# A change to a kernel

A Trainium2 kernel in raw Bass. Each change is traced through the code before it is run; then its result is given, and at the end why.

## The inputs

From the reference program:

~~~python
kernel_name = 'mk_gnn_preln_d4_gnn_r32_7aa908'
~~~

The reference program's inputs, by name, type and shape:

~~~text
x: float32 [1024, 128]
src: int32 [16384]
dst: int32 [16384]
edge_weight: float32 [16384]
L0_gnn_Wm1: float32 [256, 256]
L0_gnn_bm1: float32 [256]
L0_gnn_Wm2: float32 [256, 256]
L0_gnn_bm2: float32 [256]
L0_gnn_Wn1: float32 [512, 512]
L0_gnn_bn1: float32 [512]
L0_gnn_Wn2: float32 [512, 128]
L0_gnn_bn2: float32 [128]
L1_gnn_W0: float32 [128, 128]
L1_gnn_a_src0: float32 [4, 32]
L1_gnn_a_dst0: float32 [4, 32]
L1_gnn_b0: float32 [128]
L1_gnn_W1: float32 [128, 128]
L1_gnn_a_src1: float32 [4, 32]
L1_gnn_a_dst1: float32 [4, 32]
L1_gnn_b1: float32 [128]
L1_gnn_W2: float32 [128, 128]
L1_gnn_a_src2: float32 [4, 32]
L1_gnn_a_dst2: float32 [4, 32]
L1_gnn_b2: float32 [128]
L1_gnn_ln0_g: float32 [128]
L1_gnn_ln0_b: float32 [128]
L1_gnn_ln1_g: float32 [128]
L1_gnn_ln1_b: float32 [128]
L2_gnn_W: float32 [128, 128]
L2_gnn_b: float32 [128]
L3_gnn_W1: float32 [128, 128]
L3_gnn_b1: float32 [128]
L3_gnn_W2: float32 [128, 128]
L3_gnn_b2: float32 [128]
~~~

## The kernel

This version passes the check below. Parts that the changes do not touch are left out, as marked.

~~~python
from contextlib import ExitStack
import concourse.bass as bass
from concourse import mybir
from concourse.alu_op_type import AluOpType as ALU
P = 128
N, E, D = 1024, 16384, 128
NB = N // P
T = E // P
F2 = 2 * D
PAIR = 2 * P
NPAIR = E // PAIR + NB
NCH = 2 * NPAIR
NASK = NPAIR + 2
HEADS, C = 4, 32
CAP = 10
LN_EPS = 1e-5
SLOPE = 0.2
FRAC = 1.0 / 1024.0
FAR = -1e30
BANK = 512
fp32, bf16, fp16 = mybir.dt.float32, mybir.dt.bfloat16, mybir.dt.float16
i32, u32, i16 = mybir.dt.int32, mybir.dt.uint32, mybir.dt.int16
ACT = mybir.ActivationFunctionType
AX = mybir.AxisListType
class Chain:
    def __init__(self, eng, sem):
        self.eng, self.sem, self.count, self.base = eng, sem, 0, 0
    def __call__(self, ins):
        ins.then_inc(self.sem, 1)
        self.count += 1
        self.eng.wait_ge(self.sem, self.base + self.count)
def gnn_kernel(nc, I, out):
    ctx = ExitStack()
    with ctx:
        sems = {}
        def S(name):
            if name not in sems:
                sems[name] = ctx.enter_context(nc.semaphore(name))
            return sems[name]
        def sb(name, shape, dt=fp32):
            return ctx.enter_context(nc.sbuf_tensor(name, shape, dt))
        PS = ctx.enter_context(nc.psum_tensor("PS", [P, 8 * BANK], fp32))
        def bank(k, n=1):
            return PS[:, k * BANK:(k + n) * BANK]
        pid = sb("pid", [P, 1])
        iota = sb("iota", [P, NCH])
        early = sb("early", [P, 2, 2 * F2])
        iotaN = early[:, 0, :].bitcast(fp16)
        ident = sb("ident", [P, P])
        before = sb("before", [P, P])
        beforeb = sb("beforeb", [P, P], bf16)
        notbefb = sb("notbefb", [P, P], bf16)
        ones = sb("ones", [P, P])
        onesb = sb("onesb", [P, P], bf16)
        x = sb("x", [P, NB, D])
        srci = sb("srci", [P, T], i32)
# ... lines 57 to 78 left out
        BT = sb("BT", [P, NB, N])
        bflat = BT[:].rearrange("p b n -> p (b n)")
        PQ = bflat[:, NB * N // 2:NB * N].rearrange("p (b t f) -> p b t f", b=NB, t=2)
# ... lines 82 to 84 left out
        CT = sb("CT", [P, NB, N])
        cflat = CT[:].rearrange("p b n -> p (b n)")
        H = cflat[:, 0:N].rearrange("p (b t) -> p b t", b=NB)
# ... lines 88 to 100 left out
        RING = 4
        late = sb("late", [P, 2, 2 * F2])
        m2s = late[:, 0, :].rearrange("p (k f) -> p k f", k=2)
        OHlo = m2s[:].rearrange("p k f -> p (k f)").rearrange("p (r n) -> p r n", r=RING)
        KV = cflat[:, 3 * N:3 * N + RING * 2 * NCH].rearrange("p (r k c) -> p r k c", r=RING, k=2)
        tabs = sb("tabs", [P, 2 * NB + 1], i32)
        skey = sb("skey", [P, NCH], i32)
        sew = sb("sew", [P, 3, NCH])
        sew0 = sb("sew0", [P, NCH])
        sewv = sb("sewv", [P, NCH])
        sewb = sb("sewb", [P, NCH], bf16)
        ssrc = sb("ssrc", [P, NCH], i32)
        gidx = sb("gidx", [P, NASK, 4], i32)
        gsrc, sdst = gidx[:, 0:NPAIR, 0:2], gidx[:, 0:NPAIR, 2:4]
        paired = lambda t: t[:].rearrange("p (g k) -> p g k", k=2)
        srcl = sb("srcl", [P, NCH])
        dstf = sb("dstf", [P, NCH])
        valid = sb("valid", [P, NCH])
        rngp = sb("rngp", [P, 2, NCH])
        rngm = sb("rngm", [P, 2, NCH])
        rngf = sb("rngf", [P, 2, NPAIR])
        rngi = sb("rngi", [P, NPAIR], i32)
        nfrom = sb("nfrom", [P, NPAIR])
        stg = sb("stg", [P, 2, 4], u32)
        G = sb("G", [P, 2, 2, 2, F2])
        edge = sb("edge", [P, 2, 2 * F2])
        MS = edge[:, 0, :].rearrange("p (k f) -> p k f", k=2)
        m1T = edge[:, 1, :].rearrange("p (k e) -> p k e", k=4)
        hots = sb("hots", [P, N], bf16)
        OHs = hots[:, 0:PAIR].rearrange("p (k n) -> p k n", k=2)
        OHe = hots[:, PAIR:N].rearrange("p (k j n) -> p k j n", k=2, j=3)
        scratch = sb("scratch", [P, 2, PAIR])
        OHs32, prod = (scratch[:, i, :].rearrange("p (k n) -> p k n", k=2) for i in range(2))
        OHc = sb("OHc", [P, 2, P], fp16)
        OHd = sb("OHd", [P, 2, N + P], bf16)
        rank = sb("rank", [P, 2])
        keepv = sb("keepv", [P, 2])
        msum = sb("msum", [P, 2, N])
        sqj = sb("sqj", [P, D])
        cntf = sb("cntf", [P, N])
        zeros = hn[:].rearrange("p b f -> p (b f)").bitcast(bf16)
        Ptab = nc.dram_tensor("Ptab", [N, F2], fp32, kind="Internal").ap()
        Qtab = nc.dram_tensor("Qtab", [N, F2], fp32, kind="Internal").ap()
        Wn1 = G[:].rearrange("p s t k f -> p (s t k f)").rearrange("p (k n) -> p k n", k=4)
        Wn2 = late[:, 1, :].rearrange("p (k n) -> p k n", k=4)
        bn1 = sb("bn1", [P, 4])
        bn2 = sb("bn2", [P, D])
        catT = [msum[:, 0, :], msum[:, 1, :], hnT[:]]
        n1T = sb("n1T", [P, 4, N])
        SK = n1T[:].rearrange("p m n -> p (m n)").bitcast(bf16).rearrange("p (b n) -> p b n", b=NB)
# ... lines 151 to 155 left out
        EXT = D + 2 * HEADS
# ... lines 157 to 161 left out
        HX = sb("HX", [P, NB, HEADS, C + 1])
        AL = sb("AL", [P, NB, 2 * HEADS])
# ... lines 164 to 171 left out
        SKT = sb("SKT", [P, NB, N], bf16)
        RINGS = 3
        TT = [early[:].rearrange("p i f -> p (i f)"), late[:].rearrange("p i f -> p (i f)"),
              Ur[:].rearrange("p b f -> p (b f)")[:, 0:N]]
        Eb = [cntf[:], hnT[:], Wm[:].rearrange("p w k f -> p (w k f)")]
        EC = [G[:, i, :, :, :].rearrange("p t k f -> p (t k f)") for i in range(2)]\
# ... lines 178 to 180 left out
        UNITS = HEADS * NB
# ... lines 182 to 184 left out
        POOLED = sum(not on_dve(n) for n in range(UNITS))
        pooled = lambda n: sum(not on_dve(m) for m in range(n))
        held = lambda n: n - pooled(n)
        OT = OHd[:].rearrange("p k n -> p (k n)").bitcast(fp32)[0:C + 1, 0:N]
        Y = hn
# ... lines 190 to 193 left out
        HP = msum[:].rearrange("p i n -> p (i n)").bitcast(bf16)[:, 0:3 * NB * (D + 1)]\
# ... lines 195 to 242 left out
        def _(eng):
            g = nc.gpsimd
            g.iota(pid[:], pattern=[[0, 1]], base=0, channel_multiplier=1,
                   allow_small_or_imprecise_dtypes=True).then_inc(S("iotas"), 1)
            g.iota(iota[:], pattern=[[1, NCH]], base=0, channel_multiplier=0,
                   allow_small_or_imprecise_dtypes=True).then_inc(S("iotas"), 1)
            g.iota(iotaN[:], pattern=[[1, N]], base=0, channel_multiplier=0,
                   allow_small_or_imprecise_dtypes=True).then_inc(S("iotas"), 1)
            eng.wait_ge(S("hn_Tp"), 1)
# ... lines 252 to 256 left out
            def gather(i, s, first=False):
                if not first:
                    eng.wait_ge(S("msg_ready"), 2 * i - 1 + s)
                g.tensor_copy(stg[:, s, :], gidx[:, bass.ds(2 * i + s, 1), :].rearrange("p o k -> p (o k)"))\
                 .then_inc(S("stg_ready"), 1)
                eng.wait_ge(S("stg_ready"), 2 * i + s + 1)
                g.sem_inc(S("pairs_asked"), 1)
                for t, tab in ((0, Ptab), (1, Qtab)):
                    for k in range(2):
                        g.indirect_dma_start(
                            out=G[:, s, t, k, :], out_offset=None, in_=tab,
                            in_offset=bass.IndirectOffsetOnAxis(ap=stg[:, s, 2 * t + k:2 * t + k + 1], axis=0),
                        ).then_inc(S(f"slot{s}_landed"), 16)
            gather(0, 0, first=True)
            g.sem_inc(S("gathered"), 1)
            eng.wait_ge(S("spans_masked"), 1)
            g.partition_all_reduce(rngm[:].rearrange("p a c -> p (a c)"), rngp[:].rearrange("p a c -> p (a c)"),
                                   P, bass.bass_isa.ReduceOp.max).then_inc(S("spans_reduced"), 1)
            gather(0, 1, first=True)
            eng.wait_ge(S("slot0_landed"), 64)
# ... lines 277 to 298 left out
        def _(eng):
            a = nc.scalar
            def layernorm(k):
                eng.wait_ge(S(f"{k}_var"), 1)
                a.activation(sd[:], ve[:], ACT.Sqrt).then_inc(S(f"{k}_sd"), 1)
# ... lines 304 to 309 left out
            eng.wait_ge(S("ln0_Tp"), 1)
            a.activation(hT[:], bank(0, 2), ACT.Copy).then_inc(S("ln0_hT"), 1)
            for b in range(NB):
                eng.wait_ge(S("PQ_done"), b + 1)
                a.activation(PQ[:, b, :, :].rearrange("p t f -> p (t f)"), bank(2 + b % 2), ACT.Copy)\
                    .then_inc(S("PQ_ready"), 1)
            eng.wait_ge(S("norms_inverted"), 1)
            for b in range(NB):
                a.activation(hn[:, b, :], h[:, b, 0:D], ACT.Copy, scale=nrm[:, b:b + 1]).then_inc(S("hn_ready"), 1)
            eng.wait_ge(S("hn_Tp"), 1)
            a.activation(hnT[:], bank(0, 2), ACT.Copy).then_inc(S("hnT_ready"), 1)
            for b in range(NB):
                eng.wait_ge(S("sim_done"), b + 1)
                a.activation(Esim[:, b, :], bank(2 + b % 2), ACT.Exp).then_inc(S("esim_ready"), 1)
            for b in range(NB):
                eng.wait_ge(S("u_done"), b + 1)
                a.activation(Ur[:, b, :], bank(b % 2)[:, 0:D + 1], ACT.Copy).then_inc(S("u_ready"), 1)
            eng.wait_ge(S("WgT_done"), 1)
            a.activation(WgT[:].rearrange("p l f -> p (l f)"), bank(4), ACT.Copy).then_inc(S("WgT_ready"), 1)
            a.activation(Wx[:, :, 0:D], Wg[:, 0:3, :], ACT.Copy).then_inc(S("Wx_ready"), 1)
            eng.wait_ge(S("Wa_done"), 1)
            a.activation(Wx[:, :, D:EXT], bank(4)[:, 0:3 * 2 * HEADS].rearrange("p (l c) -> p l c", l=3), ACT.Copy)\
                .then_inc(S("Wx_ready"), 1)
            eng.wait_ge(S("tabs"), 1)
            eng.wait_ge(S("weights_split"), 1)
            eng.wait_ge(S("t_done"), 1)
            a.activation(m1T[:].rearrange("p k e -> p (k e)"), bank(6), ACT.Relu).then_inc(S("m1_ready"), 1)
            def scaled_onehots(g):
                for k in range(2):
                    for j in range(3):
                        a.activation(OHe[:, k, j, :], OHs[:, k, :], ACT.Copy, scale=sew[:, j, bass.ds(2 * g + k, 1)])
                eng.wait_ge(S("pair_done"), g + 1)
                a.activation(OHs32[:], OHs[:], ACT.Copy).then_inc(S("scaled_ready"), 1)
            with eng.Fori(0, NB) as b:
                g0 = eng.value_load(tabs[0:1, bass.ds(b, 1)], min_val=0, max_val=NPAIR - 2)
                end = eng.value_load(tabs[0:1, bass.ds(b + NB, 1)], min_val=1, max_val=NPAIR - 1)
                with eng.Fori(g0, end) as g:
                    eng.wait_ge(S("src_onehots"), g + 1)
                    eng.wait_ge(S("counts_added"), g + 1)
                    scaled_onehots(g)
                    eng.wait_ge(S("m2_done"), g + 1)
                    a.activation(m2s[:].rearrange("p k e -> p (k e)"), bank(7), ACT.Relu).then_inc(S("m2_ready"), 1)
                    eng.wait_ge(S("t_done"), g + 2)
                    a.activation(m1T[:].rearrange("p k e -> p (k e)"), bank(6), ACT.Relu).then_inc(S("m1_ready"), 1)
                eng.wait_ge(S("pair_done"), end + 1)
                a.activation(BT[:, bass.ds(b, 1), :].rearrange("p o n -> p (o n)"), bank(2, 2), ACT.Copy)\
                    .then_inc(S("weights_out"), 1)
                a.activation(msum[:, :, bass.ds(b * P, P)], bank(4)[:, 0:F2].rearrange("p (f n) -> p f n", f=2),
                             ACT.Copy)\
                    .then_inc(S("msum_out"), 1)
            for b in range(NB):
                eng.wait_ge(S("SKT_done"), b + 1)
                a.activation(SKT[:, :, b * P:(b + 1) * P],
                             bank(6 + b % 2).bitcast(bf16).rearrange("p (j n) -> p j n", j=NB), ACT.Copy,
                             scale=1.0 / FRAC).then_inc(S("SKT_ready"), 1)
            eng.wait_ge(S("catT_done"), 1)
            a.activation(catT[2], bank(4, 2), ACT.Copy).then_inc(S("catT_ready"), 1)
            eng.wait_ge(S("wn_loaded"), 16 * 7)
            eng.wait_ge(S("loops_added"), 1)
# ... lines 369 to 373 left out
            def transposed(k):
                eng.wait_ge(S(f"{k}_Tp"), 1)
                a.activation(hT[:], bank(0, 2), ACT.Copy).then_inc(S(f"{k}_hT"), 1)
            def to_gat(k, gain, shift):
                eng.wait_ge(S(f"{k}_scaled"), 1)
                for b in range(NB // 2, NB):
                    a.activation(h[:, b, 0:D], (x if k == "ln1" else Y)[:, b, :], ACT.Identity, bias=nmr[:, b:b + 1],
                                 scale=rstd[:, b:b + 1]).then_inc(S("normed_act"), 1)
                for half in range(2):
                    eng.wait_ge(S(f"{k}_Tp"), half + 1)
                    a.activation(hT[:, half * BANK:(half + 1) * BANK], bank(half), ACT.Relu, bias=shift, scale=gain)\
                        .then_inc(S(f"{k}_hT"), 1)
            layernorm("ln1")
            to_gat("ln1", 1.0, 0.0)
            for l in range(3):
                def distances(hd):
                    eng.wait_ge(S("gat_rowD_done"), HEADS * l + hd + 1)
                    a.activation(Crow[:, hd % 2, :], bank(Arow(hd), 2), ACT.Copy, scale=SLOPE - 1.0)\
                        .then_inc(S("gat_rowC"), 1)
                distances(0)
                eng.wait_ge(S("gat_ext_done"), l + 1)
                for i, nb in enumerate((3, 3, 2)):
                    ext = bank(4 + i)[:, 0:nb * EXT].rearrange("p (b c) -> p b c", c=EXT)
                    a.activation(AL[:, 3 * i:3 * i + nb, :], ext[:, :, D:EXT], ACT.Copy)
                    a.activation(HX[:, 3 * i:3 * i + nb, :, 0:C], ext[:, :, 0:D].rearrange("p b (h c) -> p b h c", c=C),
                                 ACT.Copy).then_inc(S("gat_ext"), 1)
                distances(1)
                def sums_out(hd):
                    if hd:
                        eng.wait_ge(S("sumsT"), (HEADS - 1) * l + hd)
                    eng.wait_ge(S("gat_pv_half"), HEADS * l + hd + 1)
                    a.activation(OT[:, 0:BANK], bank(0)[0:C + 1, :], ACT.Copy).then_inc(S("sums"), 1)
                    eng.wait_ge(S("gat_pv"), UNITS * l + NB * (hd + 1))
                    a.activation(OT[:, BANK:N], bank(1)[0:C + 1, :], ACT.Copy).then_inc(S("sums"), 1)
                def exponentials(n):
                    eng.wait_ge(S("gat_bounded"), POOLED * l + pooled(n) + 1)
                    a.activation(Eb[pooled(n) % RINGS], Eb[pooled(n) % RINGS], ACT.Exp, bias=1.0, scale=-1.0)\
                        .then_inc(S("gat_exp"), 1)
                for n in range(UNITS):
# ... lines 413 to 419 left out
                    else:
                        if pooled(n) >= RINGS:
                            eng.wait_ge(S("gat_ec"), POOLED * l + pooled(n) - RINGS + 1)
                        a.activation(Eb[pooled(n) % RINGS], TT[n % RINGS], ACT.Relu, bias=s2n[:, j, hd:hd + 1], scale=-1.0)\
                            .then_inc(S("gat_bounded"), 1)
                    if n and not on_dve(n - 1):
# ... lines 426 to 444 left out
        def _(eng):
            v = nc.vector
            link = Chain(eng, S("vector_chain"))
            def link_all(send):
                for b in range(NB):
                    last = send(b)
                link(last)
            def layernorm(k, src, dst, relu=True):
# ... lines 453 to 463 left out
                if relu:
                    v.tensor_scalar(dst[:, :, 0:D], dst[:, :, 0:D], 0.0, None, ALU.max).then_inc(S(f"{k}_h"), 1)
            def to_gat(k, src):
                link_all(lambda b: v.bn_aggr(bmv[:, b, :], bst[:, b, :]))
# ... lines 468 to 488 left out
            link(v.tensor_copy(blkf[:], blki[:]))
            link_all(lambda b: v.tensor_scalar(H[:, b, :], blkf[:], float(b), None, ALU.is_equal))
            link(v.tensor_tensor_scan(cs[:].rearrange("p b t -> p (b t)"), onesT[:],
                                      H[:].rearrange("p b t -> p (b t)"), 0.0, ALU.mult, ALU.add))
# ... lines 493 to 495 left out
            eng.wait_ge(S("iotas"), 3)
            v.tensor_scalar(ident[:], iota[:, 0:P], pid[:], None, ALU.is_equal)
            link(v.tensor_scalar(before[:], iota[:, 0:P], pid[:], None, ALU.is_gt))
            v.tensor_copy(beforeb[:], before[:])
            v.tensor_scalar(notbefb[:], iota[:, 0:P], pid[:], None, ALU.is_le)
            v.tensor_copy(identb[:], ident[:]).then_inc(S("consts"), 1)
# ... lines 502 to 513 left out
            eng.wait_ge(S("norms"), 1)
            link(v.tensor_scalar(nrm[:], nrm[:], 1e-12, None, ALU.max))
            v.reciprocal(nrm[:], nrm[:]).then_inc(S("norms_inverted"), 1)
            eng.wait_ge(S("wg_loaded"), 16 * 17)
# ... lines 518 to 525 left out
            link(v.tensor_copy(npf[:], npi[:]))
            link(v.tensor_scalar(npf[:], npf[:], 1.0, None, ALU.max))
            link(v.tensor_tensor_scan(pb[:], onesT[:, 0:NB], npf[:], 0.0, ALU.mult, ALU.add))
            link(v.tensor_copy(tabs[:, NB:2 * NB], pb[:]))
# ... lines 530 to 549 left out
            for t in range(T):
                u = t % RING
                if t >= RING:
                    eng.wait_ge(S("sort_free"), t - RING + 1)
                v.tensor_scalar(OHlo[:, u, :], iota[:, 0:P], lo[:, t:t + 1], None, ALU.is_equal)
                v.scalar_tensor_tensor(KV[:, u, :, :], iota[:].unsqueeze(1).to_broadcast([P, 2, NCH]), hi[:, t:t + 1],
                                       carried[:, :, t:t + 1].to_broadcast([P, 2, NCH]), ALU.is_equal, ALU.mult)\
                    .then_inc(S("sort_onehots"), 1)
            eng.wait_ge(S("sort_free"), T)
            link(v.tensor_scalar(sew0[:], bank(5)[:, 0:NCH], -1.0, None, ALU.add))
            link(v.tensor_copy(skey[:], sew0[:]))
            link(v.tensor_scalar(ssrc[:], skey[:], 10, None, ALU.arith_shift_right))
            v.tensor_scalar(sdst, paired(skey), N - 1, None, ALU.bitwise_and).then_inc(S("indices_ready"), 1)
            v.tensor_scalar(gsrc, paired(ssrc), 0, None, ALU.max).then_inc(S("indices_ready"), 1)
            v.tensor_copy(sewv[:], bank(5)[:, NCH:2 * NCH]).then_inc(S("sort_read"), 1)
            eng.wait_ge(S("indices_ready"), 2)
            v.tensor_scalar(valid[:], sew0[:], 0.0, None, ALU.is_ge)
            v.tensor_copy(paired(dstf), sdst)
            link(v.tensor_scalar(paired(skey), sdst, 7, None, ALU.arith_shift_right))
            link(v.tensor_copy(sew0[:], skey[:]))
            link(v.scalar_tensor_tensor(rngp[:, 1, :], sew0[:], 1.0, valid[:], ALU.add, ALU.mult))
            link(v.tensor_scalar(sew0[:], sew0[:], -1.0, float(NB), ALU.mult, ALU.add))
            v.tensor_tensor(rngp[:, 0, :], sew0[:], valid[:], ALU.mult).then_inc(S("spans_masked"), 1)
            link(v.tensor_scalar(ssrc[:], ssrc[:], P - 1, None, ALU.bitwise_and))
            link(v.tensor_copy(srcl[:], ssrc[:]))
            link(v.scalar_tensor_tensor(srcl[:], srcl[:], 1.0, valid[:], ALU.add, ALU.mult))
            link(v.tensor_scalar(srcl[:], srcl[:], -1.0, None, ALU.add))
            for k in range(2):
                last = v.tensor_scalar(OHs[:, k, :], iotaN[:, 0:P], srcl[:, k:k + 1], None, ALU.is_equal)
            last.then_inc(S("src_onehots"), 1)
            for k in range(2):
                v.tensor_scalar(OHd[:, k, 0:N], iotaN[:], dstf[:, k:k + 1], None, ALU.is_equal)
            eng.wait_ge(S("sort_read"), 1)
            for k in range(3):
                link(v.tensor_copy(sewb[:], sewv[:]))
                link(v.tensor_copy(sew[:, k, :], sewb[:]))
                if k < 2:
                    link(v.tensor_tensor(sewv[:], sewv[:], sew[:, k, :], ALU.subtract))
            v.tensor_copy(rank[:], sew[:, 0, 0:2]).then_inc(S("weights_split"), 1)
            eng.wait_ge(S("gathered"), 2)
            v.tensor_tensor(MS[:], G[:, 0, 0, :, :], G[:, 0, 1, :, :], ALU.add).then_inc(S("msg_ready"), 1)
            eng.wait_ge(S("spans_reduced"), 1)
            link(v.tensor_reduce(rngf[:], rngm[:].rearrange("p a (g k) -> p a g k", k=2), AX.X, ALU.max))
            link(v.tensor_scalar(rngf[:, 1, :], rngf[:, 1, :], 1.0, -1.0, ALU.max, ALU.add))
            link(v.tensor_scalar(rngf[:, 0, :], rngf[:, 0, :], -1.0, float(NB), ALU.mult, ALU.add))
            link(v.tensor_tensor(rngf[:, 0, :], rngf[:, 0, :], rngf[:, 1, :], ALU.min))
            link(v.tensor_tensor(rngf[:, 1, :], rngf[:, 1, :], rngf[:, 0, :], ALU.subtract))
            link(v.tensor_scalar(rngf[:, 1, :], rngf[:, 1, :], 2.0, None, ALU.add))
# ... lines 598 to 600 left out
            link(v.tensor_scalar(nfrom[:], rngf[:, 1, :], -2.0, float(NB), ALU.mult, ALU.add))
            link(v.tensor_tensor(nfrom[:], nfrom[:], rngf[:, 0, :], ALU.min))
            link(v.tensor_scalar(rngf[:, 1, :], rngf[:, 1, :], 2.0, -1.0, ALU.mult, ALU.add))
            link(v.tensor_tensor(rngf[:, 1, :], rngf[:, 1, :], nfrom[:], ALU.add))
            v.scalar_tensor_tensor(rngi[:], nfrom[:], float(NB), rngf[:, 1, :], ALU.mult, ALU.add)\
                .then_inc(S("spans"), 1)
            def message(g):
                slot = g & 1
                eng.wait_ge(S("gathered"), g + 2)
                eng.wait_ge(S("t_done"), g)
                v.tensor_tensor(MS[:].rearrange("p k f -> p (k f)"),
                                G[:, bass.ds(slot, 1), 0, :, :].rearrange("p o k f -> p (o k f)"),
                                G[:, bass.ds(slot, 1), 1, :, :].rearrange("p o k f -> p (o k f)"),
                                ALU.add).then_inc(S("msg_ready"), 1)
            eng.wait_ge(S("gathered"), 3)
            eng.wait_ge(S("t_done"), 1)
            v.tensor_tensor(MS[:], G[:, 1, 0, :, :], G[:, 1, 1, :, :], ALU.add).then_inc(S("msg_ready"), 1)
            with eng.Fori(0, NB) as b:
                g0 = eng.value_load(tabs[0:1, bass.ds(b, 1)], min_val=0, max_val=NPAIR - 2)
                end = eng.value_load(tabs[0:1, bass.ds(b + NB, 1)], min_val=1, max_val=NPAIR - 1)
                with eng.Fori(g0, end) as g:
                    eng.wait_ge(S("ranks_restarted"), b + 1)
                    eng.wait_ge(S("ranks_done"), g + 1)
                    for k in range(2):
                        last = v.tensor_tensor_reduce(prod[:, k, :], OHs[:, k, :], bank(5)[:, k * P:(k + 1) * P],
                                                      -FRAC, 1.0 + CAP * FRAC, ALU.mult, ALU.add, rank[:, k:k + 1])
                    last.then_inc(S("ranks_read"), 1)
                    eng.wait_ge(S("ranks_read"), g + 1)
                    v.tensor_scalar(keepv[:], rank[:], 1.0, 1.0 + FRAC, ALU.max, ALU.min).then_inc(S("keep_ready"), 1)
                    eng.wait_ge(S("keep_ready"), g + 1)
                    for k in range(2):
                        last = v.tensor_scalar(OHc[:, k, :], OHs[:, k, :], keepv[:, k:k + 1], None, ALU.mult)
                    last.then_inc(S("counts_ready"), 1)
                    message(g + 2)
                    eng.wait_ge(S("ranks_added"), g + 1)
                    eng.wait_ge(S("scaled_ready"), g + 1)
                    eng.wait_ge(S("counts_ready"), g + 1)
                    for k in range(2):
                        last = v.tensor_scalar(OHs[:, k, :], iotaN[:, 0:P], srcl[:, bass.ds(2 * g + 2 + k, 1)], None,
                                               ALU.is_equal)
                    last.then_inc(S("src_onehots"), 1)
                    eng.wait_ge(S("counts_added"), g + 2)
                    for k in range(2):
                        v.tensor_scalar(OHd[:, k, 0:N], iotaN[:], dstf[:, bass.ds(2 * g + 2 + k, 1)], None, ALU.is_equal)
                eng.wait_ge(S("pair_done"), end + 1)
                ct = CT[:, bass.ds(b, 1), :].rearrange("p o n -> p (o n)")
                whole = cntf[:, 0:N // 2].bitcast(i16)
                v.tensor_scalar(ct, bank(0, 2), 1.0, None, ALU.mult).then_inc(S("counts_out"), 1)
                eng.wait_ge(S("counts_out"), b + 1)
                v.tensor_scalar(whole, ct, 1.0, None, ALU.mult).then_inc(S("ct_out"), 1)
                eng.wait_ge(S("ct_out"), b + 1)
                v.tensor_tensor(SK[:, bass.ds(b, 1), :].rearrange("p o n -> p (o n)"), ct, whole, ALU.subtract)\
                    .then_inc(S("kept_out"), 1)
                eng.wait_ge(S("kept_out"), b + 1)
            link(v.reciprocal(rden[:], Ur[:, :, D]))
            link(v.tensor_scalar(rden[:], rden[:], -1.0, None, ALU.mult))
            eng.wait_ge(S("SKT_done"), 1)
# ... lines 658 to 661 left out
            link_all(lambda b: v.tensor_tensor(CT[:, b, b * P:(b + 1) * P], CT[:, b, b * P:(b + 1) * P], ident[:],
                                               ALU.add))
            v.tensor_copy(rank[:], rden[:, 0:2]).then_inc(S("loops_added"), 1)
            every = lambda ap: ap.unsqueeze(1).to_broadcast([P, NB, D])
            nodes = lambda k: bank(k, 2).rearrange("p (b f) -> p b f", f=D)
            eng.wait_ge(S("n2_done"), 1)
            link(v.tensor_tensor(Ur[:, :, 0:D], nodes(0), every(bn2[:]), ALU.add))
            link(v.scalar_tensor_tensor(x[:], Ur[:, :, 0:D], 0.0, x[:], ALU.max, ALU.add))
            link_all(lambda b: v.bn_stats(bst[:, b, :], x[:, b, :]))
            to_gat("ln1", x)
# ... lines 672 to 676 left out
            for l in range(3):
                def maxima(hd, blocks):
                    eng.wait_ge(S("gat_rowS_done"), HEADS * l + hd + 1)
                    for i in blocks:
                        n = NB * hd + i
                        if n >= 2:
                            eng.wait_ge(S("gat_smax"), UNITS * l + n - 1)
                        v.tensor_tensor_reduce(junk[n % 2], bank(Srow(hd), 2), mask[:, i, :], 1.0, 2 * FAR,
                                               ALU.add, ALU.max, Sx[:, i, hd:hd + 1]).then_inc(S("gat_smax"), 1)
                def columns(hd):
                    eng.wait_ge(S("gat_smax"), UNITS * l + NB * (hd + 1))
                    dcol = AL[:, :, HEADS + hd]
                    d8, below = (bank(Srow(hd))[:, i * NB:(i + 1) * NB] for i in range(2))
                    link(v.tensor_scalar(d8, dcol, 1.0 - SLOPE, None, ALU.mult))
                    link(v.scalar_tensor_tensor(below, Sx[:, :, hd], -SLOPE, d8, ALU.mult, ALU.add))
                    v.scalar_tensor_tensor(Aall[:, :, hd], Sx[:, :, hd], -1.0, below, ALU.mult, ALU.min)                        .then_inc(S("cols_ready"), 1)
                def divide(hd, half):
                    o = bank(Arow(hd) + (half.start * 2 // NB))[:, 0:NB * (C + 1)].rearrange("p (b c) -> p b c", c=C + 1)[:, half, :]
                    link(v.reciprocal(rden[:, half], o[:, :, C]))
                    return v.tensor_tensor(Y[:, half, hd * C:(hd + 1) * C], o[:, :, 0:C],
                                           rden[:, half].unsqueeze(2).to_broadcast([P, half.stop - half.start, C]),
                                           ALU.mult)
# ... lines 699 to 704 left out
                for n in range(UNITS):
# ... lines 706 to 713 left out
                    v.scalar_tensor_tensor(TT[n % RINGS], Crow[:, hd % 2, :], s8[:, j, hd:hd + 1], bank(Arow(hd), 2),
                                           ALU.max, ALU.add).then_inc(S("gat_tt"), 1)
                    if hd + 1 < HEADS and j < 6:
                        maxima(hd + 1, ((0,), (1, 2), (3,), (4, 5), (6,), (7,))[j])
                        if j == 5:
                            columns(hd + 1)
                    if on_dve(n - 1):
                        eng.wait_ge(S("gat_exp_dve"), (UNITS - POOLED) * l + held(n))
                        eng.wait_ge(S("gat_pv"), UNITS * l + n - RINGS)
                        v.scalar_tensor_tensor(EC[(n - 1) % RINGS], bank(6, 2), 2.0, CT[:, (n - 1) % NB, :],
                                               ALU.min, ALU.mult).then_inc(S("gat_ec_dve"), 1)
                    if hd and j == 3:
                        eng.wait_ge(S("sumsT"), (HEADS - 1) * l + hd)
# ... lines 727 to 729 left out
                v.scalar_tensor_tensor(EC[(UNITS - 1) % RINGS], bank(6, 2), 2.0, CT[:, NB - 1, :],
                                       ALU.min, ALU.mult).then_inc(S("gat_ec_dve"), 1)
                for i in range(2):
                    half = slice(i * NB // 2, (i + 1) * NB // 2)
# ... lines 734 to 745 left out
            for k in range(3):
                link(v.tensor_copy(HP[:, k, :, :], h[:] if k == 0 else Ur[:]))
                if k < 2:
                    link(v.tensor_tensor(Ur[:], h[:] if k == 0 else Ur[:], HP[:, k, :, :], ALU.subtract))
            v.tensor_copy(rank[:], rden[:, 0:2]).then_inc(S("HP_ready"), 1)
            eng.wait_ge(S("mean_done"), 1)
            link_all(lambda b: v.tensor_copy(cnt[:, b:b + 1],
# ... lines 753 to 775 left out
        def _(eng):
            t = nc.tensor
            def transpose_nodes(src, banks):
                for b in range(NB):
                    last = t.transpose(PS[:, banks * BANK + b * P:banks * BANK + (b + 1) * P], src[:, b, 0:D], ident[:])
                return last
# ... lines 782 to 796 left out
            def similar(b):
                other = N // 2 * (1 - b // (NB // 2))
                if b >= 2:
                    eng.wait_ge(S("esim_ready"), b - 1)
                t.matmul(bank(2 + b % 2), hnT[:, b * P:(b + 1) * P], hnT[:, other:other + N // 2],
                         start=True, stop=True).then_inc(S("sim_done"), 1)
            def matched(b):
                if b >= 2:
                    eng.wait_ge(S("u_ready"), b - 1)
                others = range(NB // 2, NB) if b < NB // 2 else range(NB // 2)
                for i, m in enumerate(others):
                    col = b % (NB // 2) * P
                    last = t.matmul(bank(b % 2)[:, 0:D + 1], Esim[:, m, col:col + P], h[:, m, :],
                                    start=(i == 0), stop=(i == NB // 2 - 1))
                last.then_inc(S("u_done"), 1)
            for i in range(T):
                eng.wait_ge(S("sort_onehots"), i + 1)
                t.matmul(bank(5)[:, 0:2 * NCH], OHlo[:, i % RING, :], KV[:, i % RING, :, :].rearrange("p k c -> p (k c)"),
                         start=(i == 0), stop=(i == T - 1)).then_inc(S("sort_free"), 1)
                if i == 8:
# ... lines 817 to 844 left out
                t.matmul(bank(k), zeros[:, 0:P], zeros[:, 0:BANK], start=True, stop=True)
            def transposes():
                for k in range(2):
                    for f in range(2):
                        last = t.transpose(bank(6)[:, (2 * f + k) * P:(2 * f + k + 1) * P],
                                           MS[:, k, f * P:(f + 1) * P], ident[:])
                last.then_inc(S("t_done"), 1)
            def second_layer(k):
                to = bank(7)[:, k * F2:(k + 1) * F2]
                t.matmul(to, onesb[:], bm2p[:], start=True, stop=False)
                t.matmul(to, m1T[:, k, :], Wm2[:, 0, :], start=False, stop=False)
                return t.matmul(to, m1T[:, 2 + k, :], Wm2[:, 1, :], start=False, stop=True)
            def ranks(pairs):
                for region, tri, k in pairs:
                    last = t.matmul(bank(5)[:, region * P:(region + 1) * P], tri[:], OHs[:, k, :],
                                    start=False, stop=False, skip_group_check=True)
                return last
            t.sem_inc(S("pair_done"), 1)
            t.sem_inc(S("ranks_done"), 1)
            t.sem_inc(S("counts_added"), 1)
            eng.wait_ge(S("bm2_parts"), 1)
            eng.wait_ge(S("msg_ready"), 1)
            transposes()
            eng.wait_ge(S("spans"), 1)
            with eng.Fori(0, NB) as b:
                g0 = eng.value_load(tabs[0:1, bass.ds(b, 1)], min_val=0, max_val=NPAIR - 2)
                end = eng.value_load(tabs[0:1, bass.ds(b + NB, 1)], min_val=1, max_val=NPAIR - 1)
                eng.wait_ge(S("src_onehots"), g0 + 1)
                ranks(((0, beforeb, 0), (1, onesb, 0), (1, beforeb, 1))).then_inc(S("ranks_restarted"), 1)
                with eng.Fori(g0, end) as g:
                    eng.wait_ge(S("m1_ready"), g + 1)
                    eng.wait_ge(S("msg_ready"), g + 2)
                    transposes()
                    second_layer(0)
                    second_layer(1).then_inc(S("m2_done"), 1)
                    eng.wait_ge(S("ranks_read"), g + 1)
                    ranks(((0, notbefb, 0), (0, onesb, 1), (1, notbefb, 1))).then_inc(S("ranks_added"), 1)
                    span = eng.value_load(rngi[0:1, bass.ds(g, 1)], min_val=1, max_val=NB * NB - 1)
                    eng.wait_ge(S("scaled_ready"), g + 1)
                    eng.wait_ge(S("counts_ready"), g + 1)
                    with eng.Fori(span >> 3, (span & 7) + 1, 2) as d:
                        for k in range(2):
                            for i in range(2):
                                at = d * P + i * P
                                dst = OHd[:, k, bass.ds(at, P)]
                                t.matmul(PS[:, bass.ds(at, P)], OHc[:, k, :], dst,
                                         start=False, stop=False, skip_group_check=True)
                                for j in range(3):
                                    t.matmul(PS[:, bass.ds(at + 2 * BANK, P)], OHe[:, k, j, :], dst,
                                             start=False, stop=False, skip_group_check=True)
                    eng.wait_ge(S("src_onehots"), g + 2)
                    ranks(((0, beforeb, 0),)).then_inc(S("counts_added"), 1)
                    ranks(((1, onesb, 0), (1, beforeb, 1))).then_inc(S("ranks_done"), 1)
                    eng.wait_ge(S("m2_ready"), g + 1)
                    for f in range(2):
                        for k in range(2):
                            last = t.matmul(bank(4)[:, f * P:(f + 1) * P], m2s[:, k, f * P:(f + 1) * P],
                                            OHs32[:, k, :],
                                            start=False, stop=False, skip_group_check=True)
                    last.then_inc(S("pair_done"), 1)
                eng.wait_ge(S("counts_out"), b + 1)
                eng.wait_ge(S("msum_out"), b + 1)
                for k in range(6):
                    t.matmul(bank(k), zeros[:, 0:P], zeros[:, 0:BANK], start=True, stop=True)
            eng.wait_ge(S("kept_out"), NB)
            for b in range(NB):
                if b >= 2:
                    eng.wait_ge(S("SKT_ready"), b - 1)
                for j in range(NB):
                    last = t.transpose(bank(6 + b % 2).bitcast(bf16)[:, j * P:(j + 1) * P],
                                       SK[:, b, j * P:(j + 1) * P], identb[:])
                last.then_inc(S("SKT_done"), 1)
            eng.wait_ge(S("u_final"), NB)
            transpose_nodes(hn, 4).then_inc(S("catT_done"), 1)
            eng.wait_ge(S("wn_loaded"), 16 * 7)
# ... lines 920 to 937 left out
            def normed(k, turn):
                for half in range(2):
                    for i in range(NB // 2):
                        b = half * NB // 2 + i
                        eng.wait_ge(S("normed_act" if half else "normed_dve"), turn * NB // 2 + i + 1)
                        last = t.transpose(PS[:, b * P:(b + 1) * P], h[:, b, 0:D], ident[:])
                    last.then_inc(S(f"{k}_Tp"), 1)
# ... lines 945 to 959 left out
                def row(to, col, half):
                    return t.matmul(bank(to + half), Wx[:, l, D + col:D + col + 1].to_broadcast([P, P]),
                                    hT[:, half * BANK:(half + 1) * BANK], start=True, stop=True)
                def sources(hd):
                    row(Srow(hd), hd, 0)
                    row(Srow(hd), hd, 1).then_inc(S("gat_rowS_done"), 1)
                def distances(hd):
                    row(Arow(hd), HEADS + hd, 0)
                    row(Arow(hd), HEADS + hd, 1).then_inc(S("gat_rowD_done"), 1)
                def rows(hd):
                    eng.wait_ge(S("cols_ready"), HEADS * l + hd + 1)
                    eng.wait_ge(S("gat_rowC"), HEADS * l + hd + 1)
                    for b in range(NB):
                        to = Arow(hd) * BANK + b * P
                        last = t.matmul(PS[:, to:to + P], Aall[:, b, hd:hd + 1].to_broadcast([P, P]), ident[:],
                                        start=True, stop=True)
                    last.then_inc(S("gat_rowA_done"), 1)
                def sums_transposed(hd, half):
                    to = bank(Arow(hd) + (half if hd == HEADS - 1 else 0))
                    for i in range(half * NB // 2, (half + 1) * NB // 2):
                        last = t.transpose(to[:, i * (C + 1):(i + 1) * (C + 1)], OT[:, i * P:(i + 1) * P],
                                           ident[0:C + 1, 0:C + 1])
                    return last
# ... lines 983 to 1060 left out
_INS = ["x", "src", "dst", "edge_weight", "L0_gnn_Wm1", "L0_gnn_bm1", "L0_gnn_Wm2", "L0_gnn_bm2", "L0_gnn_Wn1",
# ... lines 1062 to 1065 left out
def kernel(**inputs):
# ... lines 1067 to 1071 left out
    for name in _INS:
        a = np.ascontiguousarray(inputs[name])
        arrays[f"in_{name}"] = a
        aps[name] = nc.dram_tensor(f"in_{name}", a.shape, mybir.dt.from_np(a.dtype), kind="ExternalInput").ap()
    out = nc.dram_tensor("out_x", (N, D), fp32, kind="ExternalOutput").ap()
# ... lines 1077 to 1080 left out
~~~

## The check

Each version is built for the chip and then run in the instruction-level simulator with its race detector on. The run must end, and the outputs must be finite and agree with the reference within bounds. A version can fail by a data race, a semaphore race, a deadlock, NaN or inf, wrong values, a read of memory that it has not written, or a refusal by the build. The simulator fills memory that was never written with NaN and refuses most reads of bytes that still belong to an earlier tile.

## Change 1, to the kernel above

~~~diff
--- before.py
+++ after.py
@@ -113,7 +113,7 @@
         gidx = sb("gidx", [P, NASK, 4], i32)
         gsrc, sdst = gidx[:, 0:NPAIR, 0:2], gidx[:, 0:NPAIR, 2:4]
         paired = lambda t: t[:].rearrange("p (g k) -> p g k", k=2)
-        srcl = sb("srcl", [P, NCH])
+        srcl = sb("srcl", [P, NCH + 2])
         dstf = sb("dstf", [P, NCH])
         valid = sb("valid", [P, NCH])
         rngp = sb("rngp", [P, 2, NCH])
@@ -132,6 +132,7 @@
         scratch = sb("scratch", [P, 2, PAIR])
         OHs32, prod = (scratch[:, i, :].rearrange("p (k n) -> p k n", k=2) for i in range(2))
         OHc = sb("OHc", [P, 2, P], fp16)
+        OHa = sb("OHa", [P, 2, P], bf16)
         OHd = sb("OHd", [P, 2, N + P], bf16)
         rank = sb("rank", [P, 2])
         keepv = sb("keepv", [P, 2])
@@ -337,9 +338,11 @@
             def scaled_onehots(g):
                 for k in range(2):
                     for j in range(3):
-                        a.activation(OHe[:, k, j, :], OHs[:, k, :], ACT.Copy, scale=sew[:, j, bass.ds(2 * g + k, 1)])
+                        last = a.activation(OHe[:, k, j, :], OHs[:, k, :], ACT.Copy,
+                                            scale=sew[:, j, bass.ds(2 * g + k, 1)])
+                last.then_inc(S("scaled_ready"), 1)
                 eng.wait_ge(S("pair_done"), g + 1)
-                a.activation(OHs32[:], OHs[:], ACT.Copy).then_inc(S("scaled_ready"), 1)
+                a.activation(OHs32[:], OHs[:], ACT.Copy).then_inc(S("widened"), 1)
             with eng.Fori(0, NB) as b:
                 g0 = eng.value_load(tabs[0:1, bass.ds(b, 1)], min_val=0, max_val=NPAIR - 2)
                 end = eng.value_load(tabs[0:1, bass.ds(b + NB, 1)], min_val=1, max_val=NPAIR - 1)
@@ -571,14 +574,18 @@
             link(v.tensor_scalar(sew0[:], sew0[:], -1.0, float(NB), ALU.mult, ALU.add))
             v.tensor_tensor(rngp[:, 0, :], sew0[:], valid[:], ALU.mult).then_inc(S("spans_masked"), 1)
             link(v.tensor_scalar(ssrc[:], ssrc[:], P - 1, None, ALU.bitwise_and))
-            link(v.tensor_copy(srcl[:], ssrc[:]))
-            link(v.scalar_tensor_tensor(srcl[:], srcl[:], 1.0, valid[:], ALU.add, ALU.mult))
-            link(v.tensor_scalar(srcl[:], srcl[:], -1.0, None, ALU.add))
+            link(v.memset(srcl[:, NCH:NCH + 2], -1.0))
+            link(v.tensor_copy(srcl[:, 0:NCH], ssrc[:]))
+            link(v.scalar_tensor_tensor(srcl[:, 0:NCH], srcl[:, 0:NCH], 1.0, valid[:], ALU.add, ALU.mult))
+            link(v.tensor_scalar(srcl[:, 0:NCH], srcl[:, 0:NCH], -1.0, None, ALU.add))
             for k in range(2):
                 last = v.tensor_scalar(OHs[:, k, :], iotaN[:, 0:P], srcl[:, k:k + 1], None, ALU.is_equal)
             last.then_inc(S("src_onehots"), 1)
             for k in range(2):
                 v.tensor_scalar(OHd[:, k, 0:N], iotaN[:], dstf[:, k:k + 1], None, ALU.is_equal)
+            for k in range(2):
+                last = v.tensor_scalar(OHa[:, k, :], iotaN[:, 0:P], srcl[:, 2 + k:3 + k], None, ALU.is_equal)
+            last.then_inc(S("next_onehots"), 1)
             eng.wait_ge(S("sort_read"), 1)
             for k in range(3):
                 link(v.tensor_copy(sewb[:], sewv[:]))
@@ -612,36 +619,53 @@
                                 G[:, bass.ds(slot, 1), 0, :, :].rearrange("p o k f -> p (o k f)"),
                                 G[:, bass.ds(slot, 1), 1, :, :].rearrange("p o k f -> p (o k f)"),
                                 ALU.add).then_inc(S("msg_ready"), 1)
+            def read_ranks(onehots):
+                for k in range(2):
+                    last = v.tensor_tensor_reduce(prod[:, k, :], onehots[:, k, :], bank(5)[:, k * P:(k + 1) * P],
+                                                  -FRAC, 1.0 + CAP * FRAC, ALU.mult, ALU.add, rank[:, k:k + 1])
+                last.then_inc(S("ranks_read"), 1)
+            def keep_few():
+                v.tensor_scalar(keepv[:], rank[:], 1.0, 1.0 + FRAC, ALU.max, ALU.min).then_inc(S("keep_ready"), 1)
+            def count_onehots():
+                for k in range(2):
+                    last = v.tensor_scalar(OHc[:, k, :], OHs[:, k, :], keepv[:, k:k + 1], None, ALU.mult)
+                last.then_inc(S("counts_ready"), 1)
             eng.wait_ge(S("gathered"), 3)
             eng.wait_ge(S("t_done"), 1)
             v.tensor_tensor(MS[:], G[:, 1, 0, :, :], G[:, 1, 1, :, :], ALU.add).then_inc(S("msg_ready"), 1)
             with eng.Fori(0, NB) as b:
                 g0 = eng.value_load(tabs[0:1, bass.ds(b, 1)], min_val=0, max_val=NPAIR - 2)
                 end = eng.value_load(tabs[0:1, bass.ds(b + NB, 1)], min_val=1, max_val=NPAIR - 1)
+                eng.wait_ge(S("ranks_restarted"), b + 1)
+                read_ranks(OHs)
+                eng.wait_ge(S("ranks_read"), g0 + b + 1)
+                keep_few()
+                eng.wait_ge(S("keep_ready"), g0 + b + 1)
+                count_onehots()
                 with eng.Fori(g0, end) as g:
-                    eng.wait_ge(S("ranks_restarted"), b + 1)
-                    eng.wait_ge(S("ranks_done"), g + 1)
-                    for k in range(2):
-                        last = v.tensor_tensor_reduce(prod[:, k, :], OHs[:, k, :], bank(5)[:, k * P:(k + 1) * P],
-                                                      -FRAC, 1.0 + CAP * FRAC, ALU.mult, ALU.add, rank[:, k:k + 1])
-                    last.then_inc(S("ranks_read"), 1)
-                    eng.wait_ge(S("ranks_read"), g + 1)
-                    v.tensor_scalar(keepv[:], rank[:], 1.0, 1.0 + FRAC, ALU.max, ALU.min).then_inc(S("keep_ready"), 1)
-                    eng.wait_ge(S("keep_ready"), g + 1)
-                    for k in range(2):
-                        last = v.tensor_scalar(OHc[:, k, :], OHs[:, k, :], keepv[:, k:k + 1], None, ALU.mult)
-                    last.then_inc(S("counts_ready"), 1)
-                    message(g + 2)
                     eng.wait_ge(S("ranks_added"), g + 1)
                     eng.wait_ge(S("scaled_ready"), g + 1)
-                    eng.wait_ge(S("counts_ready"), g + 1)
+                    eng.wait_ge(S("widened"), g + 1)
+                    eng.wait_ge(S("counts_ready"), g + b + 1)
                     for k in range(2):
                         last = v.tensor_scalar(OHs[:, k, :], iotaN[:, 0:P], srcl[:, bass.ds(2 * g + 2 + k, 1)], None,
                                                ALU.is_equal)
                     last.then_inc(S("src_onehots"), 1)
+                    message(g + 2)
                     eng.wait_ge(S("counts_added"), g + 2)
                     for k in range(2):
                         v.tensor_scalar(OHd[:, k, 0:N], iotaN[:], dstf[:, bass.ds(2 * g + 2 + k, 1)], None, ALU.is_equal)
+                    eng.wait_ge(S("ranks_done"), g + 2)
+                    read_ranks(OHa)
+                    eng.wait_ge(S("ranks_read"), g + b + 2)
+                    keep_few()
+                    eng.wait_ge(S("keep_ready"), g + b + 2)
+                    eng.wait_ge(S("src_onehots"), g + 2)
+                    count_onehots()
+                    for k in range(2):
+                        last = v.tensor_scalar(OHa[:, k, :], iotaN[:, 0:P], srcl[:, bass.ds(2 * g + 4 + k, 1)], None,
+                                               ALU.is_equal)
+                    last.then_inc(S("next_onehots"), 1)
                 eng.wait_ge(S("pair_done"), end + 1)
                 ct = CT[:, bass.ds(b, 1), :].rearrange("p o n -> p (o n)")
                 whole = cntf[:, 0:N // 2].bitcast(i16)
@@ -854,9 +878,9 @@
                 t.matmul(to, onesb[:], bm2p[:], start=True, stop=False)
                 t.matmul(to, m1T[:, k, :], Wm2[:, 0, :], start=False, stop=False)
                 return t.matmul(to, m1T[:, 2 + k, :], Wm2[:, 1, :], start=False, stop=True)
-            def ranks(pairs):
+            def ranks(pairs, onehots=OHs):
                 for region, tri, k in pairs:
-                    last = t.matmul(bank(5)[:, region * P:(region + 1) * P], tri[:], OHs[:, k, :],
+                    last = t.matmul(bank(5)[:, region * P:(region + 1) * P], tri[:], onehots[:, k, :],
                                     start=False, stop=False, skip_group_check=True)
                 return last
             t.sem_inc(S("pair_done"), 1)
@@ -873,15 +897,15 @@
                 ranks(((0, beforeb, 0), (1, onesb, 0), (1, beforeb, 1))).then_inc(S("ranks_restarted"), 1)
                 with eng.Fori(g0, end) as g:
                     eng.wait_ge(S("m1_ready"), g + 1)
+                    second_layer(0)
+                    second_layer(1).then_inc(S("m2_done"), 1)
                     eng.wait_ge(S("msg_ready"), g + 2)
                     transposes()
-                    second_layer(0)
-                    second_layer(1).then_inc(S("m2_done"), 1)
-                    eng.wait_ge(S("ranks_read"), g + 1)
+                    eng.wait_ge(S("ranks_read"), g + b + 1)
                     ranks(((0, notbefb, 0), (0, onesb, 1), (1, notbefb, 1))).then_inc(S("ranks_added"), 1)
                     span = eng.value_load(rngi[0:1, bass.ds(g, 1)], min_val=1, max_val=NB * NB - 1)
                     eng.wait_ge(S("scaled_ready"), g + 1)
-                    eng.wait_ge(S("counts_ready"), g + 1)
+                    eng.wait_ge(S("counts_ready"), g + b + 1)
                     with eng.Fori(span >> 3, (span & 7) + 1, 2) as d:
                         for k in range(2):
                             for i in range(2):
@@ -892,9 +916,10 @@
                                 for j in range(3):
                                     t.matmul(PS[:, bass.ds(at + 2 * BANK, P)], OHe[:, k, j, :], dst,
                                              start=False, stop=False, skip_group_check=True)
-                    eng.wait_ge(S("src_onehots"), g + 2)
-                    ranks(((0, beforeb, 0),)).then_inc(S("counts_added"), 1)
-                    ranks(((1, onesb, 0), (1, beforeb, 1))).then_inc(S("ranks_done"), 1)
+                    eng.wait_ge(S("next_onehots"), g + 1)
+                    ranks(((0, beforeb, 0),), OHa).then_inc(S("counts_added"), 1)
+                    ranks(((1, onesb, 0), (1, beforeb, 1)), OHa).then_inc(S("ranks_done"), 1)
+                    eng.wait_ge(S("widened"), g + 1)
                     eng.wait_ge(S("m2_ready"), g + 1)
                     for f in range(2):
                         for k in range(2):
@@ -904,6 +929,7 @@
                     last.then_inc(S("pair_done"), 1)
                 eng.wait_ge(S("counts_out"), b + 1)
                 eng.wait_ge(S("msum_out"), b + 1)
+                eng.wait_ge(S("ranks_read"), end + b + 1)
                 for k in range(6):
                     t.matmul(bank(k), zeros[:, 0:P], zeros[:, 0:BANK], start=True, stop=True)
             eng.wait_ge(S("kept_out"), NB)
~~~

### Trace

1. The hunks in order.
- `srcl` grows from NCH to NCH+2 columns. NPAIR = 16384/256 + 8 = 72, so NCH = 144 and the new columns are 144 and 145.
- New buffer `OHa`, [P,2,P] bf16, 512 B per partition.
- ScalarE: the last of the six OHe activations now increments `scaled_ready`; the OHs32 copy increments the new `widened`.
- VectorE prologue: memset of `srcl[:, 144:146]`, chain on 0:NCH, and OHa built from columns 2 and 3 with `next_onehots`.
- VectorE loop: rank read, keep and count run once per block before the pair loop, then at the end of each pair from OHa. Thresholds become g+b+1 and g+b+2. `message` moves after the OHs rebuild.
- TensorE: `ranks` takes an operand; the second layer precedes the transposes; waits on `next_onehots`, `widened`, and `ranks_read` before zeroing.

2. Bounds of the new index. In trip g the OHa rebuild reads columns 2g+4 and 2g+5. `end` has max_val NPAIR-1 = 71, so g ≤ 70 and the columns are 144 and 145, which the memset wrote. The memset is linked, so it finished before any reader. The `sew` reads stay at 2g+k ≤ 141, and `dstf` at 2g+3 ≤ 143. Bounds hold.

3. Count of `ranks_read`. Suppose block 0 has pairs 0..2 (g0=0, end=3). Before the loop: value 1, wait g0+b+1 = 1. In trip 0 the read makes 2, wait g+b+2 = 2. After trip 2: 4. Block 1 has g0 = end: its pre-read makes 5, wait 3+1+1 = 5. That presumes g0 of block b+1 equals end of block b, which the original `g+1` counts and `src_onehots` g0+1 also require. `keep_ready` and `counts_ready` follow the same sequence. After block 0, TensorE waits `ranks_read` end+b+1 = 4: matched.

4. TensorE in trip g waits `ranks_read` g+b+1. In trip 0, block 0 that is 1, the pre-read. In trip 3, block 1, it is 5, the pre-read of block 1. `counts_ready` g+b+1 gives the same pairing. Could the last read of block 0 meet it? That makes 4, below 5, so no.

5. Do block-boundary values stay right? In block 0's last trip, g=2, OHa holds pair 3; its ranks go into bank 5 and are read, and OHc is made from OHs of pair 3. Then zeroing clears bank 5, and block 1 restarts ranks from OHs of pair 3: `src_onehots` g0+1 = 4 is one prologue increment plus three trips. The pre-read gives fresh ranks and OHc is rewritten. The extra work is thrown away, as it was before.

6. Is OHc overwritten while TensorE reads it? In trip g, count matmuls read OHc and OHd. TensorE then issues `ranks(...)` with `counts_added`; value g+2 after trip g, counting the initial sem_inc. The Trainium skill states matmuls complete in program order, so `counts_added` g+2 means the count matmuls are done. VectorE waits `counts_added` g+2 before the OHd rebuild, `read_ranks`, and `count_onehots`. The pre-loop `count_onehots` of block 1 follows `ranks_restarted` b+1, later still. It closes. Against VectorE's own earlier OHc writes, the pre-loop write of block b follows the last trip's write with `counts_ready` unwaited between. After the inner loop VectorE waits `pair_done` end+1, `counts_out`, and others, but none names `counts_ready`.

7. Does that write-after-write matter? Both are on one VectorE queue. The last trip's OHc write is followed by the OHa rebuild, `next_onehots`, then the block tail. The tail waits `counts_out` b+1, `ct_out` and `kept_out`, whose instructions are later on the same strict-FIFO engine and have completed; ScalarE/VectorE queues are strict FIFO by the Trainium skill's PSUM page. The prior kernel likewise leaves two writes such as `OHd` ordered only by queue. In-order completion of a later increment covers the earlier write. No conflict is shown.

8. The rank buffers on VectorE. `rank` is written by the read, waited by `ranks_read`, read by `keep_few`; the next read's write of `rank` comes after `keep_ready` was waited. `keepv` is read by `count_onehots` in trip g and rewritten by `keep_few` in trip g+1. In between comes `counts_ready` g+b+1 at the head of the trip: in trip g+1 it asks g+b+2, which is exactly the last count. Across blocks, the tail waits cover it. `prod` is write-only, and each `read_ranks` that writes it is followed by a wait on `ranks_read`.

9. OHa write to read. The rebuild in trip g increments `next_onehots` to g+2. `read_ranks(OHa)` in trip g+1 needs it on VectorE, with no direct wait. It waits `ranks_done` g+3, which TensorE gives after its own wait on `next_onehots` g+2. So the read is ordered through TensorE. In trip 0, `next_onehots` 1 comes from the prologue and TensorE waits g+1 = 1. It closes.

10. OHa read to overwrite. TensorE reads OHa in the matmuls up to `ranks_done` g+2; VectorE waits that before `read_ranks`, and its own read was followed by a `ranks_read` g+b+2 wait. The rebuild is later. It closes.

11. OHs overwrite. Readers: ScalarE OHe (`scaled_ready`) and OHs32 copy (`widened`), VectorE `count_onehots` (`counts_ready`), TensorE `notbefb` (`ranks_added`), and TensorE restart matmuls (`ranks_restarted`, waited pre-loop). The pre-loop `read_ranks(OHs)` is waited by `ranks_read`. All are waited. `count_onehots` in the loop waits `src_onehots` g+2. The pre-loop read of OHs in block 0 lacks a VectorE wait on `src_onehots`, but `ranks_restarted` follows TensorE's `src_onehots` wait.

12. Bank 5. In trip g TensorE runs `notbefb` after `ranks_read` g+b+1, then `counts_added` and `ranks_done` writes; VectorE reads only after `ranks_done` g+2. The next write waits `ranks_read` g+1+b+1 = g+b+2. Zeroing waits end+b+1. At block start the restart matmuls are after zeroing on TensorE. Pre-read waits `ranks_restarted` and no further write occurs before `ranks_read`. No collision remains. Arithmetic: notbef and ones complete all of pair g in both regions, then before of the new pair is added; this equals the old sum.

13. m1T and bank 6. Second layer for g reads m1T after `m1_ready` g+1. ScalarE rewrites m1T after `t_done` g+2, the transposes issued after `second_layer`; in-order completion covers the read. Bank 6 transposes overwrite what ScalarE read before `m1_ready` g+1. Bank 7 is rewritten after `m2_ready` of g-1, still waited at the end of the preceding trip. Bank 7 holds.

14. OHs32 and OHe. ScalarE's OHs32 copy waits `pair_done` g+1, i.e. the preceding aggregation. TensorE waits `widened` before reading. OHe of trip g+1 is written after `counts_added` g+2: count matmuls finished. ScalarE's next `src_onehots` wait is g+2. `scaled_ready` on the last of six FIFO activations covers the earlier five.

15. Deadlock, with the moved `message`. VectorE trip 0 waits `ranks_added` 1. TensorE needs `m1_ready` 1, `msg_ready` 2 (two prologue messages), `ranks_read` 1 (pre-loop). It goes. VectorE waits `widened` 1: ScalarE needs `src_onehots` 1, `counts_added` 1, `pair_done` 1, all pre-incremented. Then message(2) waits `gathered` 4 and `t_done` 2, given by trip 0's transposes. Gather for pair 2 waits on `msg_ready` within the old index scheme. TensorE waits `next_onehots` 1, then `widened`, `m2_ready` 1: ScalarE gets there after `widened` and `m2_done`. VectorE gets `counts_added` 2 and `ranks_done` 2. After the last trip, TensorE waits `ranks_read` 4 for zeroing; VectorE supplies it without needing the zeroing. No cycle. The GpSimd loop is left out, but its printed waits use unchanged names.

16. OHd for pair g+1 in trip g is written after `counts_added` g+2; does TensorE know it is ready in trip g+1? Previously trip g+1's `counts_ready` came after that OHd write. Now trip g's `count_onehots` also follows the OHd write, and `counts_ready` g+b+2 is what trip g+1 waits. At a block start the pre-loop `counts_ready` is later still. In the prologue OHd precedes it as well.

17. New operands: bf16 OHa with bf16 triangles is legal as OHs was; a bf16 VectorE write to SBUF is legal. Growth is about 520 B per partition; the total cannot be formed from the lines printed.

18. The riskiest access is the VectorE rank read from OHa and bank 5 in the pair loop, closed by `eng.wait_ge(S("ranks_done"), g + 2)`. Nothing failing was found; remaining doubt is the omitted space total and the GpSimd loop. The forecast is a pass.

Verdict before the run: it passes the check (chance of passing: 82 in 100).

### Result

The version passed the check. It also gave the right result on a Trainium2 chip.

## Why change 1 passed

A near version failed with a data race:

~~~text
RaceCondition: Single-core race (core 0)
WRITE(hots) without proper synchronization with prior op READ(hots) which is DVE instruction #418, but this WRITE is only synchronized with DVE instructions through #417.
Prior Instruction I-1983 : DVE TensorScalarPtr wait:S[keep_ready]>=R[DVE_tmp_1978] out=[dt.float16@OHc_set:[[256, 128], [1, 128]]] in=[dt.bfloat16@hots_set:[[1024, 128], [1, 128]], dt.float32@keepv_set:[[2, 128], [1, 1]]] op0=AluOpType.mult reverse0=False op1=AluOpType.bypass reverse1=False apply_transpose=False is_tensor_scalar_addr=False is_scalar_tensor_tensor=False is_tensor_tensor_scan=False negate_second_output=False 
[cut]
~~~

From that version to this one:

~~~diff
--- before.py
+++ after.py
@@ -647,4 +647,5 @@
                     eng.wait_ge(S("scaled_ready"), g + 1)
                     eng.wait_ge(S("widened"), g + 1)
+                    eng.wait_ge(S("counts_ready"), g + b + 1)
                     for k in range(2):
                         last = v.tensor_scalar(OHs[:, k, :], iotaN[:, 0:P], srcl[:, bass.ds(2 * g + 2 + k, 1)], None,
~~~

The easiest place to break is the rebuild of `OHs` at the head of each pair trip. The change moves `count_onehots()`, which reads `OHs` and writes `OHc`, to the block start and the end of the trip, so it now sits shortly before that rebuild on the same VectorE queue.

The other waits there do not cover this read. `ranks_added` needs `ranks_read` on TensorE's side, and TensorE waits `counts_ready` after issuing it. `scaled_ready` and `widened` speak for ScalarE. Only `eng.wait_ge(S("counts_ready"), g + b + 1)` names the read: one count per earlier trip plus one per block entered, b+1, gives g+b+1.

The near version lacks exactly that line. Its message reports a WRITE of `hots`, which holds `OHs`, against the READ by DVE #418, with ordering only through #417. The printed prior instruction is the `OHc` product, a reader of `OHs` that waits on `keep_ready`; likely the pre-loop call, where no `src_onehots` wait follows. In the kernel before the change, `counts_ready` at g+1 protected the rebuild.

The deciding rule comes from the message: queue order on VectorE does not count as completion. The Trainium skill's VectorE page measures the hazard for a read after a write, not this write after a read. The near version on the chip: not run.

The trace in hindsight. The forecast was right. Step 11 decided it: it lists `count_onehots` with `counts_ready` among the readers waited before `OHs` is overwritten, and step 3 had the count, 4 after three trips of block 0 and 5 after block 1's pre-read. No conclusion of a step is found false, but one remark in step 7 is: the kernel before the change does not leave its `OHd` writes ordered only by queue, since between the writes of two trips VectorE waits `ranks_read` and `counts_ready`, both raised by VectorE instructions later than the first write. Step 18 ranked the bank 5 read closed by `ranks_done` as riskiest; the near run shows the `counts_ready` wait also carries the pass. Step 15 rested on the left-out gather loop and step 17 on an unprinted space total; the pass settles both, as it does step 7's reliance on later VectorE completions for `OHc`.

To carry over. When a read is moved next to the rewrite of the same buffer on one VectorE queue, check that a wait that covers the read, such as one on its own increment or on a later VectorE compute instruction's, recounted for the extra trips, or an explicit drain, stands before the rewrite.
